# A change to a kernel

A Trainium2 kernel in raw Bass. Each change is traced through the code before it is run; then its result is given, and at the end why.

## The inputs

The reference program's inputs, by name, type and shape:

~~~text
x: float32 [128, 128, 256]
adj: float32 [128, 128, 128]
L0_gnn_W_t: float32 [256, 256]
L0_gnn_b_t: float32 [256]
L0_gnn_W_h: float32 [256, 256]
L0_gnn_theta: float32 [256, 256]
L1_gnn_w_se: float32 [3, 256]
L1_gnn_b_se: float32 [3]
L1_gnn_conv1_w: float32 [256, 256, 1]
L1_gnn_bn1_g: float32 [256]
L1_gnn_bn1_b: float32 [256]
L1_gnn_bn1_m: float32 [256]
L1_gnn_bn1_v: float32 [256]
L1_gnn_conv2_w: float32 [256, 256, 17]
L1_gnn_bn2_g: float32 [256]
L1_gnn_bn2_b: float32 [256]
L1_gnn_bn2_m: float32 [256]
L1_gnn_bn2_v: float32 [256]
L1_gnn_w_msg: float32 [256, 256]
L1_gnn_b_msg: float32 [256]
L1_gnn_w_ih: float32 [768, 512]
L1_gnn_b_ih: float32 [768]
L1_gnn_w_hh: float32 [768, 256]
L1_gnn_b_hh: float32 [768]
~~~

## The kernel

This version passes the check below. Parts that the changes do not touch are left out, as marked.

~~~python
from contextlib import ExitStack
import numpy as np
import concourse.bass as bass
from concourse import mybir
F32 = mybir.dt.float32
F32R = mybir.dt.float32r
ALU = mybir.AluOpType
ACT = mybir.ActivationFunctionType
P = 128
D = 256
KD = D // P
EPS = 1e-5
TAPS = 17
L = P + TAPS // 2
SLOTS = L // 2
REST = (L - P) // 2
CW = 64
CHUNKS = D // CW
def reached(eng, sem, count):
    if isinstance(count, int) and count <= 0:
        return
    eng.wait_ge(sem, count)
def pipeline(eng, units, stages, step, peeled=0, unroll=2):
# ... lines 24 to 32 left out
def written_out(units, stages, step, unroll, lead=0):
    for i in range(-lead, units + stages - 1):
        step(i, i % unroll, i // unroll, lambda s, i=i: 0 <= i - s < units)
def kept(keep):
    half = KD * D
    w_h = keep[:, 0:half].rearrange("p (c o) -> p c o", c=KD).bitcast(F32R)
    w_l = keep[:, half:2 * half].rearrange("p (c o) -> p c o", c=KD).bitcast(F32R)
    shift_rows = keep[:, 2 * half:3 * half].rearrange("p (b d) -> p b d", b=2).bitcast(F32R)
# ... lines 41 to 47 stand in the diff
    RING = 4
    PIECES = 4
    PL = L // PIECES
    TB = 4
    TC = 2 * TAPS * TB * 4 * P // P
    LEAD = TB
    with ExitStack() as ctx:
        def sb(name, shape, dt=F32):
            return ctx.enter_context(nc.sbuf_tensor("a_" + name, shape, dt))
# ... lines 57 to 62 stand in the diff
        bt_raw = sb("bt_raw", [P, D])
        bt_hr = sb("bt_hr", [P, D], F32R)
        bt_h = sb("bt_h", [P, D])
        bt_l = sb("bt_l", [P, D])
        bt_rows = sb("bt_rows", [P, 2, D], F32R)
        ones0 = sb("ones0", [P, P])
        ones = sb("ones", [P, P], F32R)
# ... lines 70 to 76 stand in the diff
        scale = sb("scale", [P, KD])
        mscale = sb("mscale", [P, KD])
        shift = sb("shift", [P, KD])
        diag = sb("diag", [P, 2, KD, P])
        shift_h = sb("shift_h", [P, D], F32R)
        shift_l = sb("shift_l", [P, D])
# ... lines 83 to 88 stand in the diff
        xh = sb("xh", [P, 2, KD, 2 * P], F32R)
        xl = sb("xl", [P, 2, KD, 2 * P], F32R)
# ... lines 91 to 104 left out
        stats = sb("stats", [P, 2, 6])
        eps = sb("eps", [P, 2])
# ... lines 107 to 113 stand in the diff
        tr = sb("tr", [P, TC])
        th = sb("th", [P, TC], F32R)
        tl = sb("tl", [P, TC], F32R)
        gs = sb("gs", [ROWS, RING, 4, P], F32R)
        ps_hh = ctx.enter_context(nc.psum_tensor("a_ps_hh", [P, 4, 2 * D], F32))
        ps_g = ctx.enter_context(nc.psum_tensor("a_ps_g", [P, 2, D], F32))
# ... lines 120 to 126 stand in the diff
        s_wl = sem("weights_low")
        s_in = [sem(f"x_adj_loaded{b}") for b in range(RING)]
        s_xn = [sem(f"x_nodes_loaded{b}") for b in range(RING)]
# ... lines 130 to 151 left out
        s_k = sem("constants_set")
        s_ve = sem("var_eps_done")
# ... lines 154 to 160 stand in the diff
        s_ts = sem("taps_stored")
        s_gs = [sem(f"taps_stacked{b}") for b in range(RING)]
        s_gm = sem("spectra_made")
        s_gw = sem("spectra_copied")
        s_cw = sem("spectrum_weights_loaded")
        s_cn = sem("normalisation_steps")
        s_rs = sem("normalisation_rsqrt")
        s_bc = sem("normalisation_on_all_partitions")
        s_ch = sem("spectrum_weights_high")
        s_cl = sem("spectrum_weights_low")
        block = ctx.enter_context(nc.Block())
        STAGES = 8
        UNROLL = 16
        assert pairs == KD * (D // 8) and UNROLL * 8 == 2 * CW
        def taps_live(i):
# ... lines 176 to 190 stand in the diff
                    reached(sp, s_al, i - RING + 1)
                    sp.dma_start(xt[:, r], x_t[:, :, bass.ts(i, 2 * P)]).then_inc(s_in[r], 16)
                    sp.dma_start(at[:, r], adj_t[:, bass.ts(i, 2 * P)].rearrange("p (b m) -> p b m", b=2)).then_inc(s_in[r], 16)
                if ahead(0) and tn % TB == 0:
                    m = t // TB
                    here = taps[bass.ds(m, 1)]
                    reached(sp, s_tl, m)
                    sp.dma_start(tr[:, :], here.rearrange("o p c -> (o p) c")).then_inc(s_tr, 16)
                if live(4):
                    p = i - 4
                    reached(sp, s_res, p - RING + 1)
                    sp.dma_start(xn[:, n % RING], x_n[:, bass.ts(p, 2 * D)].rearrange("p (b d) -> p b d", b=2)).then_inc(s_xn[n % RING], 16)
# ... lines 203 to 217 left out
                if 0 <= piece < PIECES and ahead(10 + piece):
                    q = t - 10 - piece
                    half = q % 16 // 8
# ... lines 221 to 227 stand in the diff
                if live(9):
# ... lines 229 to 245 stand in the diff
                t, tn, tk = i + LEAD, (i + LEAD) % UNROLL, (i + LEAD) // UNROLL
                ahead = taps_live(i)
                p2 = i - 2
                def f_high(b):
# ... lines 250 to 253 left out
                    nc.scalar.activation(fh[:, u, b], ps_hh[:, 2 * u + b, 0:D], ACT.Copy, scale=roots[:, u, b:b + 1])
                def spectra_out(q, c):
                    at_step = q % 16
                    half, first = at_step // 8, at_step % 8 * 8 + 2 * c
                    if first == 0:
                        reached(act, s_spec[half], q // 16 * 16 * PIECES)
# ... lines 260 to 275 stand in the diff
                    reached(act, s_ex, p)
                    nc.scalar.activation(below[:, :, :], mix[:, u], ACT.Relu, scale=-1.0).then_inc(s_below, 1)
# ... lines 278 to 280 left out
                if live(1):
# ... lines 282 to 285 left out
                    nc.scalar.activation(xh[:, v], xt[:, r], ACT.Copy).then_inc(s_xh, 1)
                if ahead(7):
                    spectra_out(t - 7, 3)
                if live(1):
                    p = i - 1
# ... lines 291 to 296 stand in the diff
                    spectra_out(t - 6, 0)
                if ahead(1) and tn % TB == 1:
# ... lines 299 to 301 left out
                    nc.scalar.activation(th[:, :], tr[:, :], ACT.Copy).then_inc(s_th, 1)
                if live(2):
                    f_high(1)
                    reached(act, s_mix, p2 - 1)
                    nc.scalar.activation(het[:, u], ps_hh[:, 2 * u:2 * u + 2, D:2 * D], ACT.Copy).then_inc(s_het, 1)
                if ahead(6):
                    spectra_out(t - 6, 1)
                if live(7):
                    p = i - 7
                    reached(act, s_xp, p + 1)
                    reached(act, s_out[v], (p - v) * 8)
                    nc.scalar.activation(x1t[:, v], ps_t[:, :, :], ACT.Copy).then_inc(s_x1t, 1)
                if live(2):
                    reached(act, s_gp, p2 + 1)
# ... lines 316 to 321 stand in the diff
            nc.gpsimd.memset(ones0[:, :], 1.0).then_inc(s_k, 1)
            nc.gpsimd.memset(ident[:, :], 0.0).then_inc(s_k, 1)
            nc.gpsimd.memset(neg_half[:, :], -0.5).then_inc(s_k, 1)
            nc.gpsimd.memset(eps[:, :], EPS).then_inc(s_k, 1)
            pool.wait_ge(s_k, 4)
            nc.gpsimd.affine_select(out=ident[:, :], in_=ident[:, :], compare_op=ALU.not_equal, fill=1.0,
                                    base=0, pattern=[[-1, P]], channel_multiplier=1).then_inc(s_k, 1)
# ... lines 329 to 335 stand in the diff
                    if live(2):
                        reached(pool, s_dege, i - 1)
# ... lines 338 to 344 left out
                if live(1):
# ... lines 346 to 348 left out
                    nc.gpsimd.tensor_tensor(xl[:, v], xt[:, (n - 1) % RING], xh[:, v].bitcast(F32), ALU.subtract).then_inc(s_xl, 1)
                if live(4):
# ... lines 351 to 354 left out
                    nc.gpsimd.tensor_tensor(res[:, u], ex[:, :, :], xn[:, n % RING], ALU.add).then_inc(s_res, 1)
                if live(1):
                    p = i - 1
                    reached(pool, s_ah, p + 1)
                    reached(pool, s_hom, p - 1)
                    nc.gpsimd.tensor_tensor(al[:, v], at[:, (n - 1) % RING], ah[:, v].bitcast(F32), ALU.subtract).then_inc(s_al, 1)
# ... lines 361 to 413 stand in the diff
                    nc.vector.tensor_scalar(sums_eps[:, u, 0:2], ps_deg[:, :, 0], 1e-6, None, ALU.add).then_inc(s_dege, 1)
                if live(5):
                    reached(dve, s_x1, p5 - 1)
                    reached(dve, s_res, p5 + 1)
                    nc.vector.scalar_tensor_tensor(y[:, v], mix[:, v], 0.0, res[:, v], ALU.max, ALU.add).then_inc(s_y, 1)
# ... lines 419 to 423 left out
                    dve.wait_ge(s_wh, 3)
# ... lines 425 to 436 left out
                if live(5):
                    reached(dve, s_mv, p5 + 1)
                    reached(dve, s_root, p5 + 3)
                    nc.vector.scalar_tensor_tensor(sums_eps[:, v, 2:4], mv[:, v, :, 1], 1.0, eps[:, :], ALU.mult, ALU.add).then_inc(s_ve, 1)
                if live(3):
# ... lines 442 to 444 left out
                    nc.vector.scalar_tensor_tensor(gd[:, :, :], ps_g[:, :, :], 1.0, diff[:, :, :], ALU.add, ALU.mult).then_inc(s_gd, 1)
                    reached(dve, s_y, p3 - 1)
                    reached(dve, s_gd, p3 + 1)
                    nc.vector.scalar_tensor_tensor(mix[:, v], gd[:, :, :], 0.5, ps_hh[:, 2 * v:2 * v + 2, D:2 * D],
                                                   ALU.mult, ALU.add).then_inc(s_mix, 1)
# ... lines 450 to 463 left out
                if ahead(1) and tn % TB == 1:
                    m = t // TB
                    reached(dve, s_th, m + 1)
                    reached(dve, s_ts, 48 * m)
                    nc.vector.tensor_tensor(tl[:, :], tr[:, :], th[:, :].bitcast(F32), ALU.subtract).then_inc(s_tl, 1)
# ... lines 469 to 476 stand in the diff
                v = 1 - u
                t, tn, tk = i + LEAD, (i + LEAD) % UNROLL, (i + LEAD) // UNROLL
                ahead = taps_live(i)
                p2 = i - 2
                terms = [(xx, ww, c) for c in range(KD) for xx, ww in ((xl, w_hi), (xh, w_lo), (xh, w_hi))]
                def spectra(q, c):
# ... lines 483 to 488 stand in the diff
                    if b == 0:
                        reached(pe, s_xl, p2 + 1)
# ... lines 491 to 520 left out
                if live(7):
# ... lines 522 to 524 left out
                    reached(pe, s_dege, p2 + 1 if live(2) else pairs)
                    for b in range(2):
# ... lines 527 to 532 stand in the diff
                    for b in range(2):
                        for o, (xx, ww, c) in enumerate(terms):
                            last = nc.tensor.matmul(ps_g[:, b], xx[:, u, c, b * P:b * P + P], ww[:, c, 2 * D:3 * D],
                                                    start=False, stop=(b == 1 and o == len(terms) - 1))
# ... lines 537 to 554 stand in the diff
    RING = 4
    stored = 4 * KD * CHUNKS // 2
    with ExitStack() as ctx:
        def sb(name, shape, dt=F32):
            return ctx.enter_context(nc.sbuf_tensor("s_" + name, shape, dt))
# ... lines 560 to 566 stand in the diff
        hl = sb("hl", [P, 2, B, D], F32R)
# ... lines 568 to 574 stand in the diff
        s_hh = sem("conv1_high")
        s_hl = sem("conv1_low")
        s_f = sem("spectrum_done")
        s_fr = sem("spectrum_rest_copied")
        s_xs = sem("spectrum_summed")
        block = ctx.enter_context(nc.Block())
# ... lines 581 to 587 stand in the diff
            for u in range(2):
                sp.wait_ge(s_spec[u], 16 * stored)
            for pair in range(PAIRS):
                load_filters(sp, w, w_spec, s_w, pair, 2 * pair)
        @block.gpsimd
        def _(pool):
            def step(i, u, k, live):
                if live(1):
                    p, r = i - 1, (u - 1) % RING
                    reached(pool, s_xh, p + 1)
                    reached(pool, s_c1, p - 1)
                    nc.gpsimd.tensor_tensor(xl[:, (u - 1) % 2], x[:, r], xh[:, (u - 1) % 2].bitcast(F32), ALU.subtract).then_inc(s_xl, 1)
            pipeline(pool, units, 5, step, unroll=RING)
        @block.scalar
        def _(act):
            def step(i, u, k, live):
                if live(4):
                    p = i - 4
                    for b in range(B):
                        reached(act, s_f, B * p + b + 1)
                        reached(act, s_xs, B * (p - 1) + b + 1)
                        nc.scalar.activation(rest[:, b], ps_f[:, b, :, L:2 * L], ACT.Copy).then_inc(s_fr, 1)
                if live(1):
                    p, r = i - 1, (u - 1) % RING
                    at_block = k if r <= u else k - 1
                    reached(act, s_x[r], (at_block + 1) * 16)
                    reached(act, s_c1, p - 1)
                    nc.scalar.activation(xh[:, (u - 1) % 2], x[:, r], ACT.Copy).then_inc(s_xh, 1)
                if live(2):
                    p, r = i - 2, (u - 2) % RING
                    reached(act, s_c1, p + 1)
                    reached(act, s_f, B * (p - 1))
                    nc.scalar.activation(hh[:, u % 2], ps_c[:, r], ACT.Relu).then_inc(s_hh, 1)
            pipeline(act, units, 5, step, unroll=RING)
        @block.vector
        def _(dve):
            def step(i, u, k, live):
                if live(4):
                    p = i - 4
# ... lines 627 to 632 stand in the diff
                                                ps_f[:, b, :, 0:L], rest[:, b], ALU.add).then_inc(s_xs, 1)
                if live(2):
                    p, r = i - 2, (u - 2) % RING
                    reached(dve, s_hh, p + 1)
                    reached(dve, s_f, B * (p - 1))
                    nc.vector.scalar_tensor_tensor(hl[:, u % 2], ps_c[:, r], 0.0, hh[:, u % 2].bitcast(F32), ALU.max, ALU.subtract).then_inc(s_hl, 1)
            pipeline(dve, units, 5, step, unroll=RING)
        @block.tensor
        def _(pe):
            def step(i, u, k, live):
                if live(2):
                    p, r, v = i - 2, (u - 2) % RING, u % 2
                    reached(pe, s_xl, p + 1)
                    reached(pe, s_hl, p - RING + 1)
                    nc.tensor.matmul(ps_c[:, r].rearrange("p b d -> p (b d)"), ones,
                                     shift_rows.rearrange("p b d -> p (b d)"), start=True, stop=False)
                    for b in range(B):
                        nodes = slice(b * P, b * P + P)
                        passes = [q for c in range(KD) for q in ((xl, w_h, c), (xh, w_l, c), (xh, w_h, c))]
                        for t, (xx, ww, c) in enumerate(passes):
                            last = nc.tensor.matmul(ps_c[:, r, b], xx[:, v, c, nodes], ww[:, c], start=False,
                                                    stop=(b == B - 1 and t == len(passes) - 1))
                    last.then_inc(s_c1, 1)
                if live(3):
                    p, v = i - 3, (u - 3) % 2
                    reached(pe, s_hl, p + 1)
                    for b in range(B):
                        reached(pe, s_xs, B * (p - 1) + b + 1)
                        for c in range(KD):
                            nc.tensor.matmul(ps_f[:, b, c, 0:2 * L], hh[:, v, b, c * P:c * P + P], f.rearrange("p s d -> p (s d)"), start=True, stop=False)
# ... lines 663 to 669 stand in the diff
        def sb(name, shape, dt=F32):
            return ctx.enter_context(nc.sbuf_tensor("m_" + name, shape, dt))
        def sem(name):
# ... lines 673 to 679 stand in the diff
        s_hi = sem("x_then_filters_high")
        s_wl = sem("filters_low")
        s_m = sem("products_done")
        s_yc = sem("products_copied")
        s_ys = sem("real_part_subtracted")
        s_yh = sem("rest_high")
        s_yl = sem("rest_low")
        s_out = sem("y_stored")
        s_rest = [sem("rest_stored0"), sem("rest_stored1")]
        block = ctx.enter_context(nc.Block())
# ... lines 690 to 692 left out
        def place(s):
            return x_spec[:, :, bass.ds(s, 1)].rearrange("p c o r g -> p c (o r g)")
        def is_rest(s):
            return isinstance(s, int) and s < REST
        @block.sync
        def _(sp):
            def step(i, u, k, live):
                if u % 2 == 0 and live(0) and not (isinstance(i, int) and i < 2 * PAIRS):
                    reached(sp, s_wl, i - 2 * PAIRS + 2)
                    load_filters(sp, w, w_spec, s_w, u // 2 % PAIRS, i)
                if live(7):
                    s = i - 7
                    if is_rest(s):
                        reached(sp, s_yl, s + 1)
                        for part, rows in enumerate((yh, yl)):
                            sp.dma_start(y_rest[part, :, 2 * s:2 * s + 2], rows[:, s % 2].bitcast(F32)).then_inc(s_rest[s % 2], 16)
                    else:
                        reached(sp, s_ys, s)
                        sp.dma_start(y_spec[bass.ds(2 * s - 2 * REST, 2)].rearrange("d g c -> g d c"), place(s)).then_inc(s_out, 16)
            pipeline(sp, SLOTS, STAGES + 4, step, unroll=UNROLL)
            sp.wait_ge(s_out, 16 * (SLOTS - REST))
            for u in range(2):
                sp.wait_ge(s_rest[u], 16 * REST)
        @block.scalar
        def _(act):
            def step(i, u, k, live):
                if live(1):
                    s, n, v = i - 1, (u - 1) % UNROLL, (u - 1) % SPLIT
                    b = n // 2 % PAIRS
                    at_block = k if n < u else k - 1
                    reached(act, s_m, s - SPLIT + 1)
                    nc.scalar.activation(xh[:, v], x_spec[:, :, bass.ds(s, 1)].rearrange("p c o r g -> p c (o r) g"), ACT.Copy).then_inc(s_hi, 1)
                    reached(act, s_w[b], (at_block * (UNROLL // (2 * PAIRS)) + n // (2 * PAIRS) + 1) * 16)
                    nc.scalar.activation(wh[:, v], w[:, b, :, :, n % 2], ACT.Copy).then_inc(s_hi, 1)
                if live(3):
                    s, b = i - 3, (u - 3) % BUFS
                    if not is_rest(s):
# ... lines 730 to 742 stand in the diff
                if live(1):
                    s, n, v = i - 1, (u - 1) % UNROLL, (u - 1) % SPLIT
                    reached(dve, s_hi, 2 * s + 1)
                    reached(dve, s_m, s - SPLIT + 1)
                    nc.vector.tensor_tensor(xl[:, v], x_spec[:, :, bass.ds(s, 1)].rearrange("p c o r g -> p c (o r) g"),
                                            xh[:, v].bitcast(F32), ALU.subtract)
                    reached(dve, s_hi, 2 * s + 2)
                    nc.vector.tensor_tensor(wl[:, v], w[:, n // 2 % PAIRS, :, :, n % 2], wh[:, v].bitcast(F32), ALU.subtract).then_inc(s_wl, 1)
                if live(3):
                    s, b = i - 3, (u - 3) % BUFS
# ... lines 753 to 762 stand in the diff
            def three_passes(out, part, v, filters, start, stop):
                for c in range(KD):
                    for t, (xx, ww) in enumerate(((xl, wh), (xh, wl), (xh, wh))):
# ... lines 766 to 769 left out
            def step(i, u, k, live):
                if live(2):
                    s, b, v = i - 2, (u - 2) % BUFS, (u - 2) % SPLIT
                    reached(pe, s_wl, s + 1)
                    if isinstance(s, int) and s == BUFS:
                        pe.wait_ge(s_yc, 1)
# ... lines 776 to 785 left out
def phase_c(nc, G, x1_t, y_spec, y_rest, dft_i, dft_r, bn2, masks, adj_t, w_ih, w_hh, w_ms, b_ih, b_hh, b_msg, b_se, form, y_n):
    B = 4
    T = B * P
# ... lines 789 to 792 left out
    with ExitStack() as ctx:
        def sb(name, shape, dt=F32):
            return ctx.enter_context(nc.sbuf_tensor("c_" + name, shape, dt))
        def sem(name):
            return ctx.enter_context(nc.semaphore("c_" + name))
# ... lines 798 to 820 left out
        RR = 3 * B * 2 * REST
# ... lines 822 to 828 left out
        mk = sb("mk", [P, 5])
        yf = sb("yf", [P, 2, B, D])
        yr = sb("yr", [RR, 2, D], F32R)
        yh = sb("yh", [P, B, D], F32R)
        yl = sb("yl", [P, B, D], F32R)
# ... lines 834 to 836 left out
        xh = sb("xh", [P, 2, KD, T], F32R)
# ... lines 838 to 869 left out
        s_w = sem("message_weights_loaded")
        s_wg = [sem("w_hh_loaded"), sem("w_ih_loaded")]
        s_b = sem("biases_loaded")
        s_wh = sem("weights_high")
        s_wl = sem("weights_low")
        s_c = sem("constants")
        s_c1 = sem("constants_first_step")
        s_k = sem("constants_set")
        s_x = [sem("x1_loaded0"), sem("x1_loaded1")]
# ... lines 879 to 887 left out
        s_yh = sem("y_high")
        s_yl = sem("y_low")
# ... lines 890 to 894 left out
        s_ch = sem("xconv_high")
        s_cl = sem("xconv_low")
# ... lines 897 to 934 left out
        s_out = sem("output_stored")
# ... lines 936 to 938 left out
        block = ctx.enter_context(nc.Block())
# ... lines 940 to 942 left out
        def _(sp):
            sp.dma_start(wm_raw[:, :, :], w_ms).then_inc(s_w, 16)
# ... lines 945 to 952 left out
            def step(i, u, k, live):
                if live(0):
                    g = i
                    reached(sp, s_xl, g - 1)
                    sp.dma_start(x1[:, u], x1_t[:, :, bass.ts(g, T)]).then_inc(s_x[u], 16)
                    if isinstance(i, int) and i == 0:
                        rest()
                if live(1):
                    g, v = i - 1, 1 - u
                    reached(sp, s_aa, g - 1)
                    sp.dma_start(at[:, v], adj_t[:, bass.ts(g, T)].rearrange("p (b m) -> p b m", b=B)).then_inc(s_at[v], 16)
# ... lines 964 to 966 left out
                    for row, part in enumerate((0, 1, 0)):
                        rows = slice(row * (RR // 3), (row + 1) * (RR // 3))
# ... lines 969 to 981 left out
        def _(act):
# ... lines 983 to 1074 left out
        def _(pool):
            nc.gpsimd.memset(ident[:, :], 0.0).then_inc(s_k, 1)
            nc.gpsimd.memset(neg_half[:, :], -0.5).then_inc(s_k, 1)
            nc.gpsimd.memset(left[:, :, 1:3, 0:NS].bitcast(F32), 1.0).then_inc(s_k, 1)
            nc.gpsimd.memset(left[:, :, 0, 0:NS].bitcast(F32), 0.0).then_inc(s_k, 1)
            nc.gpsimd.memset(right[:, :, 0:3:2, NS:2 * NS].bitcast(F32), 1.0).then_inc(s_k, 1)
            nc.gpsimd.memset(right[:, :, 1, NS:2 * NS].bitcast(F32), 0.0).then_inc(s_k, 1)
            pool.wait_ge(s_k, 6)
            nc.gpsimd.affine_select(out=ident[:, :], in_=ident[:, :], compare_op=ALU.not_equal, fill=1.0,
                                    base=0, pattern=[[-1, P]], channel_multiplier=1).then_inc(s_k, 1)
            pool.wait_ge(s_n2c, 1)
            nc.gpsimd.tensor_tensor(rs2[:, :], ve2[:, :], neg_half[:, 0:KD], ALU.pow).then_inc(s_rs2, 1)
            def step(i, u, k, live):
                if live(4):
                    go = i - 4
                    reached(pool, s_ve, go + 1)
                    reached(pool, s_yo, B * go)
                    nc.gpsimd.tensor_tensor(rstd[:, :], var_eps[:, :], neg_half[:, :], ALU.pow).then_inc(s_rstd, 1)
            pipeline(pool, groups, 5, step)
        @block.vector
        def _(dve):
            dve.wait_ge(s_wh, 1)
            nc.vector.tensor_tensor(wm_l[:, :, :], wm_raw[:, :, :], wm_h[:, :, :].bitcast(F32), ALU.subtract).then_inc(s_wl, 1)
            def constants():
                dve.wait_ge(s_b, 112)
                nc.vector.tensor_tensor(bsum[:, :, :], bi[:, 0:2, :], bh[:, 0:2, :], ALU.add).then_inc(s_c1, 1)
                dve.wait_ge(s_c1, 1)
                nc.vector.tensor_scalar(brz[:, :, :], bsum[:, :, :], 0.5, None, ALU.mult).then_inc(s_c, 1)
# ... lines 1103 to 1182 left out
            def step(i, u, k, live):
# ... lines 1184 to 1257 left out
                if live(1):
# ... lines 1259 to 1263 left out
                    nc.vector.tensor_tensor(yl[:, :, :], yf[:, w], yh[:, :, :].bitcast(F32), ALU.subtract).then_inc(s_yl, 1)
            pipeline(dve, groups, 5, step)
        @block.tensor
        def _(pe):
            pe.wait_ge(s_wl, 1)
            pe.wait_ge(s_k, 7)
# ... lines 1270 to 1303 left out
            def step(i, u, k, live):
# ... lines 1305 to 1308 left out
                if isinstance(i, int) and i == 3:
                    pe.wait_ge(s_wl, 3)
# ... lines 1311 to 1384 left out
def similarity_factors():
    rows = np.zeros((4, 3, 9, 4), np.float32)
# ... lines 1387 to 1389 left out
def masks():
# ... lines 1391 to 1401 left out
def transforms():
    nodes = spectrum(np.arange(P))
    taps = spectrum(TAPS // 2 - np.arange(TAPS))
# ... lines 1405 to 1414 left out
def kernel(**inputs):
# ... lines 1416 to 1419 left out
    G = x.shape[0]
# ... lines 1421 to 1426 left out
    nodes, taps, back, over = transforms()
# ... lines 1428 to 1433 left out
        "w_c1": tiles(a["L1_gnn_conv1_w"][:, :, 0]),
# ... lines 1435 to 1456 left out
    x1_t = nc.dram_tensor("x1_t", (P, KD, G * P), F32, kind="Internal").ap()
    taps_s = nc.dram_tensor("taps_s", (16, 3, 2 * TAPS * 2048), F32, kind="Internal").ap()
    w_spec = nc.dram_tensor("w_spec", (KD * CHUNKS, P, L, CW), F32, kind="Internal").ap()
    y_spec = nc.dram_tensor("y_spec", (P, G, D), F32, kind="Internal").ap()
    y_rest = nc.dram_tensor("y_rest", (2, G, 2 * REST, D), F32, kind="Internal").ap()
    y_n = nc.dram_tensor("out_y", (P, G * D), F32, kind="ExternalOutput").ap()
    with ExitStack() as ctx:
# ... lines 1464 to 1475 stand in the diff
    return r.results[0]["out_y"].reshape(P, G, D).transpose(1, 0, 2)
~~~

## The check

Each version is built for the chip and then run in the instruction-level simulator with its race detector on. The run must end, and the outputs must be finite and agree with the reference within bounds. A version can fail by a data race, a semaphore race, a deadlock, NaN or inf, wrong values, a read of memory that it has not written, or a refusal by the build. The simulator fills memory that was never written with NaN and refuses most reads of bytes that still belong to an earlier tile. The race detector takes semaphore waits and drains, with what follows from them, as order. Queue order serves between TensorE's matmuls and transposes, except in the row-tile case below; on another engine it does not order a compute instruction's write after an earlier compute instruction's read, whatever the distance. It also counts as data races, when nothing orders them, two engines on one PSUM bank and 32-partition quadrant, reads included; two matmuls from different row tiles of one tiling mode into one bank and quadrant; and two Pool instructions in which different Q7 cores both read or both write the same 16 partitions, the cores being counted from each operand's start partition. A wait on an engine's compute instruction covers its earlier compute instructions. Most reads of SBUF or PSUM bytes last written under another tensor's name are refused, padding included.

## Change 1, to the kernel above

~~~diff
--- before.py
+++ after.py
@@ -41,7 +41,7 @@
     f = keep[:, 3 * half:3 * half + 2 * L].rearrange("p (s l) -> p s l", s=2).bitcast(F32R)
     ones = keep[:, 3 * half + 2 * L:3 * half + 2 * L + P].bitcast(F32R)
     return w_h, w_l, shift_rows, f, ones
-def phase_a(nc, G, x_n, x_t, adj_t, w0, b_t, masks, x1_t, taps, taps_s, dft_w, w_spec, w_c1, bn1, dft_f, keep, s_spec):
+def phase_a(nc, G, x_n, x_t, adj_t, w0, b_t, masks, x1_t, taps, taps_s, dft_w, w_spec, w_c1, bn1, dft_f, keep, s_spec, s_out, first_x, s_x):
     pairs = G // 2
     ROWS = 3 * 2 * TAPS
     GW = 2 * L
@@ -57,6 +57,7 @@
         def sem(name):
             return ctx.enter_context(nc.semaphore("a_" + name))
         spec = sb("spec", [P, 2, L, CW])
+        x1t = sb("x1t", [P, 2, KD, 2 * P])
         w_raw = sb("w_raw", [P, KD, 3 * D])
         w_hi = sb("w_hi", [P, KD, 3 * D], F32R)
         w_lo = sb("w_lo", [P, KD, 3 * D], F32R)
@@ -70,7 +71,6 @@
         ident = sb("ident", [P, P])
         mk = sb("mk", [P, 5])
         c_raw = sb("c_raw", [P, KD, D])
-        c_scaled = sb("c_scaled", [P, KD, D])
         bn = sb("bn", [P, 4, KD])
         ve = sb("ve", [P, KD])
         rs = sb("rs", [P, KD])
@@ -83,6 +83,7 @@
         shift_m = sb("shift_m", [P, D])
         f_raw = sb("f_raw", [P, L])
         c_h, c_l, shift_rows, f, ones_kept = kept(keep)
+        rows = diag.rearrange("p s c n -> p s (c n)")
         xt = sb("xt", [P, RING, KD, 2 * P])
         at = sb("at", [P, RING, 2, P])
         xn = sb("xn", [P, RING, 2, D])
@@ -107,7 +108,6 @@
         mv = sb("mv", [P, 2, 2, 2])
         neg_half = sb("neg_half", [P, 4])
         x1 = sb("x1", [P, 2, 2, D])
-        x1t = sb("x1t", [P, 2, KD, 2 * P])
         dw_raw = sb("dw_raw", [ROWS, GW])
         dw_hi = sb("dw_hi", [ROWS, GW], F32R)
         dw = sb("dw", [ROWS, GW], F32R)
@@ -120,7 +120,6 @@
         ps_hom = ctx.enter_context(nc.psum_tensor("a_ps_hom", [P, 2, D], F32))
         ps_t = ctx.enter_context(nc.psum_tensor("a_ps_t", [P, KD, 2 * P], F32))
         ps_w = ctx.enter_context(nc.psum_tensor("a_ps_w", [P, 2 * D], F32))
-        ps_scale, ps_shift = ps_w[:, 0:D], ps_w[:, D:2 * D]
         ps_deg = ps_t[:, 0, 0:4].rearrange("p (b two) -> p b two", b=2)
         s_w = sem("weights_loaded")
         s_wh = sem("weights_high")
@@ -154,7 +153,6 @@
         s_x1 = sem("x1_done")
         s_xp = sem("transposed")
         s_x1t = sem("x1t_copied")
-        s_out = [sem("x1t_stored0"), sem("x1t_stored1")]
         s_tr = sem("taps_loaded")
         s_th = sem("taps_high")
         s_tl = sem("taps_low")
@@ -176,15 +174,18 @@
             return lambda s: 0 <= i + LEAD - s < pairs
         @block.sync
         def _(sp):
-            sp.dma_start(w_raw[:, :, :], w0).then_inc(s_w, 16)
-            sp.dma_start(bt_raw[:, :], b_t.partition_broadcast(P)).then_inc(s_w, 16)
-            sp.dma_start(mk[:, :], masks).then_inc(s_w, 16)
-            sp.dma_start(dw_raw[:, :], dft_w).then_inc(s_w, 16)
+            def constants():
+                sp.dma_start(w_raw[:, :, :], w0).then_inc(s_w, 16)
+                sp.dma_start(bt_raw[:, :], b_t.partition_broadcast(P)).then_inc(s_w, 16)
+                sp.dma_start(mk[:, :], masks).then_inc(s_w, 16)
+                sp.dma_start(dw_raw[:, :], dft_w).then_inc(s_w, 16)
             def step(i, n, k, live):
                 u = n % 2
                 v = 1 - u
                 t, tn, tk = i + LEAD, (i + LEAD) % UNROLL, (i + LEAD) // UNROLL
                 ahead = taps_live(i)
+                if i == 0:
+                    constants()
                 if live(0):
                     r = n % RING
                     reached(sp, s_xl, i - RING + 1)
@@ -221,7 +222,7 @@
                     reached(sp, s_gw, 4 * (q + 1))
                     sp.dma_start(w_spec[bass.ds(2 * tk - 2 + half, 1), :, piece * PL:piece * PL + PL].rearrange("o p d c -> (o p) d c"),
                                  spec[:, half, piece * PL:piece * PL + PL]).then_inc(s_spec[half], 16)
-                if i == pairs - 8:
+                if i == 8:
                     sp.dma_start(bn[:, :, :], bn1).then_inc(s_cw, 16)
                     sp.dma_start(c_raw[:, :, :], w_c1).then_inc(s_cw, 16)
                     sp.dma_start(f_raw[:, :], dft_f).then_inc(s_cw, 16)
@@ -229,17 +230,20 @@
                     p = i - 9
                     reached(sp, s_x1t, p + 1)
                     sp.dma_start(x1_t[:, :, bass.ts(p, 2 * P)], x1t[:, v]).then_inc(s_out[v], 16)
+                    if i == pairs + 4:
+                        for b in range(RING):
+                            sp.dma_start(first_x[:, b], x1_t[:, :, bass.ts(b, 2 * P)]).then_inc(s_x[b], 16)
             written_out(pairs, 10 + PIECES, step, UNROLL, LEAD)
-            for u in range(2):
-                sp.wait_ge(s_out[u], 16 * (pairs // 2))
         @block.scalar
         def _(act):
-            act.wait_ge(s_w, 64)
-            nc.scalar.activation(w_hi[:, :, :], w_raw[:, :, :], ACT.Copy).then_inc(s_wh, 1)
-            nc.scalar.activation(bt_hr[:, :], bt_raw[:, :], ACT.Copy).then_inc(s_wh, 1)
-            nc.scalar.activation(dw_hi[:, :], dw_raw[:, :], ACT.Copy).then_inc(s_wh, 1)
-            act.wait_ge(s_k, 3)
-            nc.scalar.activation(ones[:, :], ones0[:, :], ACT.Copy).then_inc(s_wh, 1)
+            def constants():
+                act.wait_ge(s_w, 64)
+                nc.scalar.activation(w_hi[:, :, :], w_raw[:, :, :], ACT.Copy).then_inc(s_wh, 1)
+                act.wait_ge(s_k, 3)
+                nc.scalar.activation(ones[:, :], ones0[:, :], ACT.Copy).then_inc(s_wh, 1)
+            def more_constants():
+                nc.scalar.activation(dw_hi[:, :], dw_raw[:, :], ACT.Copy).then_inc(s_wh, 1)
+                nc.scalar.activation(bt_hr[:, :], bt_raw[:, :], ACT.Copy).then_inc(s_wh, 1)
             def step(i, n, k, live):
                 u = n % 2
                 v = 1 - u
@@ -260,16 +264,17 @@
                     reached(act, s_gm, 4 * q + c + 1)
                     nc.scalar.activation(spec[:, half, :, first:first + 2], ps_w[:, 0:GW].rearrange("p (d j) -> p d j", j=2),
                                          ACT.Copy).then_inc(s_gw, 1)
-                if i == pairs - 2:
-                    act.wait_ge(s_cw, 48)
+                if i == 0:
+                    constants()
+                if i == 18:
+                    act.wait_ge(s_ch, 1)
+                    nc.scalar.activation(shift_h[:, :], rows[:, 1], ACT.Copy).then_inc(s_ch, 1)
+                if i == 20:
+                    act.wait_ge(s_cn, 8)
+                    nc.scalar.activation(c_h, c_raw[:, :, :], ACT.Copy).then_inc(s_ch, 1)
+                if i == 22:
                     nc.scalar.activation(f[:, 0], f_raw[:, :], ACT.Copy).then_inc(s_ch, 1)
                     nc.scalar.activation(ones_kept, ones0[:, :], ACT.Copy)
-                if i == pairs + 4:
-                    act.wait_ge(s_bc, 1)
-                    nc.scalar.activation(shift_h[:, :], ps_shift, ACT.Copy).then_inc(s_ch, 1)
-                if i == pairs + 5:
-                    act.wait_ge(s_cn, 9)
-                    nc.scalar.activation(c_h, c_scaled[:, :, :], ACT.Copy).then_inc(s_ch, 1)
                 if live(4):
                     p = i - 4
                     reached(act, s_mix, p + 1)
@@ -291,6 +296,8 @@
                     r = (n - 1) % RING
                     reached(act, s_hom, p - 1)
                     nc.scalar.activation(ah[:, v], at[:, r], ACT.Copy).then_inc(s_ah, 1)
+                if i == 1:
+                    more_constants()
                 if live(2):
                     f_high(0)
                 if ahead(6):
@@ -316,6 +323,9 @@
                     nc.scalar.activation(ps_g[:, :, :], ps_g[:, :, :], ACT.Tanh, scale=0.5).then_inc(s_gate, 1)
                 if ahead(6):
                     spectra_out(t - 6, 2)
+                if i == 17:
+                    act.wait_ge(s_bc, 1)
+                    nc.scalar.activation(rows.rearrange("p s d -> p (s d)"), ps_w[:, 0:2 * D], ACT.Copy).then_inc(s_ch, 1)
             written_out(pairs, STAGES, step, UNROLL, LEAD)
         @block.gpsimd
         def _(pool):
@@ -329,7 +339,7 @@
             def step(i, n, k, live):
                 u = n % 2
                 v = 1 - u
-                if i == pairs - 2:
+                if i == 13:
                     pool.wait_ge(s_cn, 1)
                     nc.gpsimd.tensor_tensor(rs[:, :], ve[:, :], neg_half[:, 0:KD], ALU.pow).then_inc(s_rs, 1)
                 if live(2) or live(6):
@@ -361,53 +371,66 @@
             written_out(pairs, STAGES, step, UNROLL, LEAD)
         @block.vector
         def _(dve):
-            dve.wait_ge(s_k, 4)
-            dve.wait_ge(s_wh, 3)
-            nc.vector.tensor_tensor(w_lo[:, :, :], w_raw[:, :, :], w_hi[:, :, :].bitcast(F32), ALU.subtract).then_inc(s_wl, 1)
-            nc.vector.scalar_tensor_tensor(dw[:, :], dw_hi[:, :].bitcast(F32), mk[0:ROWS, 3:4], dw_raw[:, :],
-                                           ALU.mult, ALU.add).then_inc(s_wl, 1)
-            nc.vector.tensor_tensor(bt_l[:, :], bt_raw[:, :], bt_hr[:, :].bitcast(F32), ALU.subtract).then_inc(s_wl, 1)
-            nc.vector.tensor_scalar(bt_h[:, :], bt_hr[:, :].bitcast(F32), mk[:, 0:1], None, ALU.mult).then_inc(s_wl, 1)
-            dve.wait_ge(s_wl, 4)
-            for b in range(2):
-                nc.vector.scalar_tensor_tensor(bt_rows[:, b], bt_l[:, :], mk[:, 1:2], bt_h[:, :], ALU.mult, ALU.add).then_inc(s_wl, 1)
+            def constants():
+                dve.wait_ge(s_k, 4)
+                dve.wait_ge(s_wh, 1)
+                nc.vector.tensor_tensor(w_lo[:, :, :], w_raw[:, :, :], w_hi[:, :, :].bitcast(F32), ALU.subtract).then_inc(s_wl, 1)
+            def more_constants():
+                dve.wait_ge(s_wh, 4)
+                nc.vector.scalar_tensor_tensor(dw[:, :], dw_hi[:, :].bitcast(F32), mk[0:ROWS, 3:4], dw_raw[:, :],
+                                               ALU.mult, ALU.add).then_inc(s_wl, 1)
+                nc.vector.tensor_tensor(bt_l[:, :], bt_raw[:, :], bt_hr[:, :].bitcast(F32), ALU.subtract).then_inc(s_wl, 1)
+                nc.vector.tensor_scalar(bt_h[:, :], bt_hr[:, :].bitcast(F32), mk[:, 0:1], None, ALU.mult).then_inc(s_wl, 1)
+                dve.wait_ge(s_wl, 4)
+                for b in range(2):
+                    nc.vector.scalar_tensor_tensor(bt_rows[:, b], bt_l[:, :], mk[:, 1:2], bt_h[:, :], ALU.mult, ALU.add).then_inc(s_wl, 1)
             def step(i, n, k, live):
                 u = n % 2
                 v = 1 - u
                 t, tn, tk = i + LEAD, (i + LEAD) % UNROLL, (i + LEAD) // UNROLL
                 ahead = taps_live(i)
                 p2, p3, p5, p6 = i - 2, i - 3, i - 5, i - 6
-                if i == pairs - 3:
+                if i == 0:
+                    constants()
+                if i == 1:
+                    more_constants()
+                if i == 12:
                     dve.wait_ge(s_cw, 48)
                     nc.vector.tensor_scalar(ve[:, :], bn[:, 3], EPS, None, ALU.add).then_inc(s_cn, 1)
-                if i == pairs:
+                if i == 14:
                     dve.wait_ge(s_rs, 1)
                     nc.vector.tensor_tensor(scale[:, :], bn[:, 0], rs[:, :], ALU.mult).then_inc(s_cn, 1)
                     dve.wait_ge(s_cn, 2)
                     nc.vector.tensor_tensor(mscale[:, :], bn[:, 2], scale[:, :], ALU.mult).then_inc(s_cn, 1)
                     for c in range(KD):
                         nc.vector.tensor_scalar(diag[:, 0, c], ident[:, :], scale[:, c:c + 1], None, ALU.mult).then_inc(s_cn, 1)
-                    dve.wait_ge(s_cn, 3)
+                if i == 15:
+                    dve.wait_ge(s_cn, 5)
                     nc.vector.tensor_tensor(shift[:, :], bn[:, 1], mscale[:, :], ALU.subtract).then_inc(s_cn, 1)
                     dve.wait_ge(s_cn, 6)
                     for c in range(KD):
                         last = nc.vector.tensor_scalar(diag[:, 1, c], ident[:, :], shift[:, c:c + 1], None, ALU.mult)
                     last.then_inc(s_cn, 1)
+                if i == 19:
                     dve.wait_ge(s_ch, 1)
+                    for c in range(KD):
+                        last = nc.vector.tensor_tensor(c_raw[:, c], c_raw[:, c], rows[:, 0], ALU.mult)
+                    last.then_inc(s_cn, 1)
+                if i == 20:
+                    dve.wait_ge(s_ch, 2)
+                    nc.vector.tensor_tensor(shift_l[:, :], rows[:, 1], shift_h[:, :].bitcast(F32), ALU.subtract).then_inc(s_cn, 1)
+                if i == 21:
+                    dve.wait_ge(s_ch, 3)
+                    nc.vector.tensor_tensor(c_l, c_raw[:, :, :], c_h.bitcast(F32), ALU.subtract).then_inc(s_cl, 1)
+                if i == 23:
+                    dve.wait_ge(s_ch, 4)
                     nc.vector.tensor_tensor(f[:, 1], f_raw[:, :], f[:, 0].bitcast(F32), ALU.subtract).then_inc(s_cl, 1)
-                if i == pairs + 4:
-                    dve.wait_ge(s_ch, 2)
-                    nc.vector.tensor_tensor(shift_l[:, :], ps_shift, shift_h[:, :].bitcast(F32), ALU.subtract).then_inc(s_cn, 1)
-                    for c in range(KD):
-                        last = nc.vector.tensor_tensor(c_scaled[:, c], c_raw[:, c], ps_scale, ALU.mult)
-                    last.then_inc(s_cn, 1)
+                if i == 24:
                     nc.vector.tensor_scalar(shift_m[:, :], shift_h[:, :].bitcast(F32), mk[:, 0:1], None, ALU.mult).then_inc(s_cn, 1)
-                if i == pairs + 5:
+                if i == 25:
                     dve.wait_ge(s_cn, 10)
                     for b in range(2):
                         nc.vector.scalar_tensor_tensor(shift_rows[:, b], shift_l[:, :], mk[:, 1:2], shift_m[:, :], ALU.mult, ALU.add).then_inc(s_cl, 1)
-                    dve.wait_ge(s_ch, 3)
-                    nc.vector.tensor_tensor(c_l, c_scaled[:, :, :], c_h.bitcast(F32), ALU.subtract).then_inc(s_cl, 1)
                 if live(2):
                     reached(dve, s_deg, p2 + 1)
                     reached(dve, s_root, p2 - 1)
@@ -469,8 +492,8 @@
             written_out(pairs, STAGES, step, UNROLL, LEAD)
         @block.tensor
         def _(pe):
-            pe.wait_ge(s_wl, 6)
-            pe.wait_ge(s_wh, 4)
+            pe.wait_ge(s_wl, 1)
+            pe.wait_ge(s_wh, 2)
             pe.wait_ge(s_k, 5)
             def step(i, n, k, live):
                 u = n % 2
@@ -483,6 +506,10 @@
                     r = q % RING
                     if c == 0:
                         reached(pe, s_gs[r], 16 * (q // RING + 1))
+                    if q == 0 and c == 0:
+                        pe.wait_ge(s_wl, 2)
+                    if t == 18 + LEAD and c == 3:
+                        pe.wait_ge(s_ch, 1)
                     reached(pe, s_gw, 4 * q + c)
                     nc.tensor.matmul(ps_w[:, 0:GW], gs[:, r, c], dw[:, :], start=True, stop=True).then_inc(s_gm, 1)
                 def project(b):
@@ -527,6 +554,8 @@
                         for c in range(KD):
                             last = nc.tensor.transpose(ps_t[:, c, b * P:b * P + P], x1[:, v, b, c * P:c * P + P], ident[:, :])
                     last.then_inc(s_xp, 1)
+                if i == 2:
+                    pe.wait_ge(s_wl, 6)
                 if live(2):
                     reached(pe, s_gd, p2)
                     nc.tensor.matmul(ps_g.rearrange("p b d -> p (b d)"), ones[:, :], bt_rows.rearrange("p b d -> p (b d)"), start=True, stop=False)
@@ -537,18 +566,18 @@
                     last.then_inc(s_gp, 1)
                 if ahead(6):
                     spectra(t - 6, 2)
-                if i == pairs + 3:
-                    pe.wait_ge(s_gw, 4 * pairs)
+                if i == 17:
+                    pe.wait_ge(s_gw, 4 * (t - 6) + 3)
                     pe.wait_ge(s_cn, 7)
-                    nc.tensor.matmul(ps_scale, ones0[:, :], diag[:, 0].rearrange("p c n -> p (c n)"), start=True, stop=True)
-                    nc.tensor.matmul(ps_shift, ones0[:, :], diag[:, 1].rearrange("p c n -> p (c n)"), start=True, stop=True).then_inc(s_bc, 1)
+                    nc.tensor.matmul(ps_w[:, 0:D], ones0[:, :], diag[:, 0].rearrange("p c n -> p (c n)"), start=True, stop=True)
+                    nc.tensor.matmul(ps_w[:, D:2 * D], ones0[:, :], diag[:, 1].rearrange("p c n -> p (c n)"), start=True, stop=True).then_inc(s_bc, 1)
             written_out(pairs, STAGES, step, UNROLL, LEAD)
 PAIRS = 3
 def load_filters(sp, w, w_spec, s_w, buffer, slot):
     sp.dma_start(w[:, buffer].rearrange("p t q s r c -> p (t q) (s r c)"),
                  w_spec.rearrange("n p d c -> p n d c")[:, :, bass.ds(2 * slot, 4)].rearrange("p n d c -> p n (d c)")
                  ).then_inc(s_w[buffer], 16)
-def phase_spectrum(nc, G, x1_t, keep, x_spec, s_spec, w, w_spec, s_w):
+def phase_spectrum(nc, G, x1_t, keep, x_spec, s_spec, s_out, x, s_x, w, w_spec, s_w):
     B = 2
     T = B * P
     units = G // B
@@ -560,7 +589,6 @@
         def sem(name):
             return ctx.enter_context(nc.semaphore("s_" + name))
         w_h, w_l, shift_rows, f, ones = kept(keep)
-        x = sb("x", [P, RING, KD, T])
         xh = sb("xh", [P, 2, KD, T], F32R)
         xl = sb("xl", [P, 2, KD, T], F32R)
         hh = sb("hh", [P, 2, B, D], F32R)
@@ -568,7 +596,6 @@
         rest = sb("rest", [P, B, KD, L])
         ps_c = ctx.enter_context(nc.psum_tensor("s_ps_c", [P, RING, B, D], F32))
         ps_f = ctx.enter_context(nc.psum_tensor("s_ps_f", [P, B, KD, 2 * D], F32))
-        s_x = [sem(f"x1_loaded{b}") for b in range(RING)]
         s_xh = sem("x1_high")
         s_xl = sem("x1_low")
         s_c1 = sem("conv1_done")
@@ -581,7 +608,10 @@
         @block.sync
         def _(sp):
             def step(i, u, k, live):
-                if live(0):
+                if isinstance(i, int) and i == RING:
+                    for half in range(2):
+                        sp.wait_ge(s_out[half], 16 * (units // 2))
+                if live(0) and not (isinstance(i, int) and i < RING):
                     reached(sp, s_xl, i - RING + 1)
                     sp.dma_start(x[:, u], x1_t[:, :, bass.ts(i, T)]).then_inc(s_x[u], 16)
             pipeline(sp, units, 5, step, unroll=RING)
@@ -627,6 +657,7 @@
                     if isinstance(i, int) and i == 4:
                         for half in range(2):
                             dve.wait_ge(s_spec[half], 16 * stored)
+                            dve.wait_ge(s_out[half], 16 * (units // 2))
                     for b in range(B):
                         reached(dve, s_fr, B * p + b + 1)
                         nc.vector.tensor_tensor(x_spec.rearrange("p c s r g -> p g c (s r)")[:, bass.ds(B * p + b, 1)].rearrange("p o c d -> p (o c) d"),
@@ -663,7 +694,7 @@
                             last = nc.tensor.matmul(ps_f[:, b, c, 0:L], hl[:, v, b, c * P:c * P + P], f[:, 0], start=False, stop=True)
                         last.then_inc(s_f, 1)
             pipeline(pe, units, 5, step, unroll=RING)
-def phase_product(nc, G, x_spec, w, w_spec, y_spec, y_rest, keep, s_w):
+def phase_product(nc, G, x_spec, w, w_spec, y_spec, y_rest, keep, x_place, s_w):
     BUFS = 4
     SPLIT = 3
     with ExitStack() as ctx:
@@ -673,7 +704,7 @@
             return ctx.enter_context(nc.semaphore("m_" + name))
         wh = sb("wh", [P, SPLIT, KD, CHUNKS, 2, CW], F32R)
         wl = sb("wl", [P, SPLIT, KD, CHUNKS, 2, CW], F32R)
-        xh = sb("xh", [P, SPLIT, KD, 2, G], F32R)
+        xh = x_place.rearrange("p b c t -> p (b c t)")[:, 0:SPLIT * KD * 2 * G].rearrange("p (v c r g) -> p v c r g", v=SPLIT, c=KD, r=2).bitcast(F32R)
         xl = sb("xl", [P, SPLIT, KD, 2, G], F32R)
         yh, yl = (keep[:, n * 4 * D:(n + 1) * 4 * D].rearrange("p (b r d) -> p b r d", b=2, r=2).bitcast(F32R) for n in range(2))
         ps = ctx.enter_context(nc.psum_tensor("m_ps", [P, BUFS, 2, 2, D], F32))
@@ -730,13 +761,17 @@
                         act.wait_ge(s_yl, REST - 1)
                     reached(act, s_m, s + 1)
                     nc.scalar.activation(place(s), ps[:, b, 0], ACT.Copy).then_inc(s_yc, 1)
-                if live(3) and is_rest(i - 3):
-                    s = i - 3
-                    reached(act, s_yc, s + 1)
+                if live(5) and is_rest(i - 5):
+                    s = i - 5
                     reached(act, s_ys, s)
                     reached(act, s_rest[s % 2], 32 * (s // 2))
                     nc.scalar.activation(yh[:, s % 2], place(s), ACT.Copy).then_inc(s_yh, 1)
             pipeline(act, SLOTS, STAGES, step, unroll=UNROLL)
+        @block.gpsimd
+        def _(pool):
+            for s in range(REST):
+                pool.wait_ge(s_yh, s + 1)
+                nc.gpsimd.tensor_tensor(yl[:, s % 2], place(s), yh[:, s % 2].bitcast(F32), ALU.subtract).then_inc(s_yl, 1)
         @block.vector
         def _(dve):
             def step(i, u, k, live):
@@ -753,10 +788,6 @@
                     if not (isinstance(s, int) and s == 0):
                         reached(dve, s_yc, s + 1)
                         nc.vector.tensor_tensor(place(s)[:, 0], place(s)[:, 0], ps[:, b, 1, 0], ALU.subtract).then_inc(s_ys, 1)
-                if live(3) and is_rest(i - 3):
-                    s = i - 3
-                    reached(dve, s_yh, s + 1)
-                    nc.vector.tensor_tensor(yl[:, s % 2], place(s), yh[:, s % 2].bitcast(F32), ALU.subtract).then_inc(s_yl, 1)
             pipeline(dve, SLOTS, STAGES, step, unroll=UNROLL)
         @block.tensor
         def _(pe):
@@ -1464,12 +1495,15 @@
         keep = ctx.enter_context(nc.sbuf_tensor("keep", [P, 8 * D], F32))
         s_spec = [ctx.enter_context(nc.semaphore(f"spectra_stored{half}")) for half in range(2)]
         s_w = [ctx.enter_context(nc.semaphore(f"filters_loaded{b}")) for b in range(PAIRS)]
+        s_out = [ctx.enter_context(nc.semaphore(f"x1t_stored{u}")) for u in range(2)]
+        x = ctx.enter_context(nc.sbuf_tensor("s_x", [P, 4, KD, 2 * P], F32))
+        s_x = [ctx.enter_context(nc.semaphore(f"x1_loaded{b}")) for b in range(4)]
         phase_a(nc, G, d["x_n"], d["x_t"], d["adj_t"], d["w0"], d["b_t"], d["masks"], x1_t, d["taps"], taps_s, d["dft_w"], w_spec,
-                d["w_c1"], d["bn1"], d["dft_f"], keep, s_spec)
+                d["w_c1"], d["bn1"], d["dft_f"], keep, s_spec, s_out, x, s_x)
         x_spec = ctx.enter_context(nc.sbuf_tensor("x_spec", [P, KD, SLOTS, 2, G], F32))
         w = ctx.enter_context(nc.sbuf_tensor("m_w", [P, PAIRS, KD, CHUNKS, 2, 2, CW], F32))
-        phase_spectrum(nc, G, x1_t, keep, x_spec, s_spec, w, w_spec, s_w)
-        phase_product(nc, G, x_spec, w, w_spec, y_spec, y_rest, keep, s_w)
+        phase_spectrum(nc, G, x1_t, keep, x_spec, s_spec, s_out, x, s_x, w, w_spec, s_w)
+        phase_product(nc, G, x_spec, w, w_spec, y_spec, y_rest, keep, x, s_w)
     phase_c(nc, G, x1_t, y_spec, y_rest, d["dft_i"], d["dft_r"], d["bn2"], d["masks"], d["adj_t"], d["w_ih"], d["w_hh"], d["w_ms"],
             d["b_ih"], d["b_hh"], d["b_msg"], d["b_se"], d["form"], y_n)
     r = run_bass_kernel_spmd(nc, [arrays], core_ids=[0])
~~~

### Trace

1. Hunks in order.
 - `phase_a` signature gains `s_out, first_x, s_x`. `x1t` moves up, `c_scaled` goes, and `rows` views `diag`.
 - `ps_scale`/`ps_shift` and the local `s_out` go.
 - SP: constants move to `i == 0`, the `bn`/`c_raw`/`f_raw` loads to `i == 8`. Four loads of `first_x` come at `i == pairs + 4`, and the final `s_out` waits go.
 - ACT: constants are split over steps 0 and 1, and the normalisation moves to steps 17, 18, 20 and 22.
 - Pool `rs` moves to step 13. DVE constants go to steps 0 and 1, normalisation to steps 12 to 25.
 - PE: smaller opening waits, later `s_wl`/`s_ch` waits, broadcast into `ps_w` at `i == 17`.
 - `phase_spectrum`: `x` and `s_x` come from outside, the first four loads are skipped, and `s_out` waits are added on SP and DVE.
 - `phase_product`: `xh` becomes a view of `x_place`. The ACT write of `yh` moves from `live(3)` to `live(5)` without its `s_yc` wait, and the `yl` subtraction moves from DVE to Pool.
 - `kernel`: outer `s_out`, `x`, `s_x`.

2. Constants, `s_wh` and `s_wl`. ACT increments `s_wh` for w_hi 1, ones 2, dw_hi 3, bt_hr 4. DVE w_lo waits for 1, and its second part waits for 4. `s_wl` runs w_lo 1, dw 2, bt_l 3, bt_h 4, bt_rows 5 and 6. PE waits 1 before the steps, 2 before the first spectrum product (`q == 0 and c == 0`, step 2), and 6 at `i == 2` before `bt_rows`. PE's `s_wh` wait of 2 covers w_hi and ones. The steps from -4 to -1 carry only tap work. The counts close.

3. Can the ACT and DVE constants wait on each other? ACT's `more_constants` contains no wait. ACT's `constants` waits for `s_w` 64, which SP issues at its step 0, and for `s_k` 3. Neither depends on a DVE step. This closes.

4. Normalisation counts on `s_cn`: ve 1, scale 2, mscale 3, diag[0] 4 and 5, shift 6, diag[1] 7, c_raw 8, shift_l 9, shift_m 10. PE waits for 7 at step 17. ACT copies both halves of `ps_w` into `rows` after `s_bc` (`s_ch` 1). `diag` is being overwritten there, and its PE readers are done when `s_bc` is 1. DVE step 19 waits for `s_ch` 1. ACT step 18 makes `s_ch` 2, step 20 waits for `s_cn` 8 and makes 3, and step 22 makes 4. DVE steps 20, 21 and 23 wait for 2, 3 and 4. DVE step 25 waits for 10.

5. Is `ps_w` overwritten by PE before ACT's copy? At i = 17, t = 21, so PE has issued `spectra(t - 6, 2)` for q = 15 and waits for `s_gw` 4*15 + 3 = 63. The next user is `spectra(t - 7, 3)` at t = 22, q = 15, c = 3. The printed guard names `t == 18 + LEAD and c == 3`, and 18 + 4 = 22. That closes the bank.

6. `first_x`. At i = 68, p = 59, SP has waited for `s_x1t` 60. ACT's copies for p = 58 and 59 waited for `s_out[v] >= (p - v) * 8`, which are 464 and 464, i.e. 29 full stores of each parity. Stores 0 to 3 have therefore landed before the reads. The Trainium skill says a later DMA may rely only on the full completion count; all 29 stores are counted in full and only they could have been issued by then. `s_x[b]` reaches 16, which ACT's first wait in `phase_spectrum` takes. SP then waits for `s_out` 16 * 32 = 512 at i = 4 before loading block 4, which matches 64 stores in two parities.

7. `xh` in the product lies on `x`: 3*2*2*128 = 1536 columns, inside 4*2*256 = 2048. The readers of `x` belong to the earlier block, and `xh` is written by ACT under this name before it is read. This closes on what is printed.

8. `yh` and `yl` in the product. L = 136, so REST = (136 - 128) // 2 = 4, and slots 0 to 3 are rest slots. ACT now writes `yh` for slot s at step i = s + 5: slot 0 at 5, 1 at 6, 2 at 7, 3 at 8. Pool waits `s_yh, s + 1`, subtracts, and raises `s_yl` to s + 1. SP stores after `s_yl` s + 1, at its step s + 7. PSUM is not an operand of the Pool instruction, since `place(s)` lies in SBUF `x_spec`, so the operand is legal.

9. The dropped `reached(act, s_yc, s + 1)`. For s of 1 to 3, `s_ys >= s` follows a DVE subtraction that waited for `s_yc` s + 1. For s = 0, `s_ys` 0 is no wait, so ACT reads `place(0)` at step 5 after its own write at step 3. Is any other path present? Besides the filter loads in `s_w`, which SP issued in the earlier block, ACT has waited only for `s_m` 3 by then. The third product needs `s_wl` 3, and DVE makes that from `s_hi` 5 and 6, raised before the write of `place(0)`. Only queue order and the instructions between them (the xh and wh copies, places 1 and 2) separate the two. This is a possible read-after-write race. The Trainium skill measures staleness between consecutive dependent instructions and says one intervening DVE op removes it; it does not say how this distance counts on ScalarE. It remains open.

10. Which waits in the ACT step depend on the moved block? Inside `if live(3):`, under `if not is_rest(s):`, stands `act.wait_ge(s_yl, REST - 1)`, a wait for 3. It comes before the `live(5)` block of the same step.
 - i = 3: place(0).
 - i = 4: place(1).
 - i = 5: place(2), then yh slot 0, `s_yh` 1.
 - i = 6: place(3), then yh slot 1, `s_yh` 2.
 - i = 7: s = 4, `is_rest(4)` is false, so ACT waits for `s_yl >= 3`.

 `s_yl` has one producer, Pool. Its third increment needs `pool.wait_ge(s_yh, 3)`. The third `s_yh` increment is ACT's copy for slot 2, in the `live(5)` block of step 7, behind the wait. Pool can bring `s_yl` only to 2.

11. Can the cycle be escaped? ACT's queue is strict FIFO by the Trainium skill, so the later copy cannot overtake. No other printed line raises `s_yh` or `s_yl`. The former order put slot 2's copy at step 5 and slot 3's at step 6, both before the wait of step 7, which is why the constant 3 was reachable. The wait is the direct body of the `is_rest` test, with no hidden line between. An integer i at step 7 is not even needed: `is_rest` of anything that is not an integer is false and leads to the same wait.

12. Consequences for the others. PE fills its four banks and stops for want of `s_yc`, DVE stops at slot 4 on `s_yc` 5, and SP stops on `s_yl` 3. No engine can release ACT.

13. Weighing. The cycle ACT waits `s_yl` 3, Pool waits `s_yh` 3, ACT's copy stands behind its own wait is certain on every schedule. The `place(0)` read at step 5 comes earlier, but whether it counts as unordered at that distance is not settled. The phase A and spectrum moves close. The forecast is a hang in the product phase, with the slot 0 race as the lesser alternative.

Verdict before the run: it deadlocks (chance of passing: 3 in 100).

### Result

The version failed with a data race.

~~~text
RaceCondition: Single-core race (core 0)
READ(x_spec) without proper synchronization with prior op WRITE(x_spec) which is Activation instruction #1120, but this READ is only synchronized with Activation instructions through #1119.
Prior Instruction I-11477 : ACT Activation wait:S[m_products_done]>=1 out=[dt.float32@x_spec_set:[[34816, 128], [17408, 2], [1, 256]]] in=[dt.float32@m_ps_set:[[4096, 128], [1, 512]], 0, 1, 0] func=ActivationFunctionType.Copy  update:S[m_products_copied]++1
Current Instruction I-11490 : ACT Activation out=[dt.float32r@keep_set:[[2048, 128], [1, 512]]] in=[dt.float32@x_spec_set:[[34816, 128], [17408, 2], [1, 256]], 0, 1, 0] func=ActivationFunctionType.Copy  update:S[m_rest_high]++1
~~~

## Trying a fix

Step 9: the READ, #I-11490, is `yh` from `place(0)`; the WRITE, I-11477, is Activation #1120, its `s_yc` increment unwaited, cover ending at #1119. The dropped `s_yc` wait must return. Step 10's `s_yl` cycle remains; putting the `live(5)` block first breaks it with the guard's count intact.

~~~diff
--- before.py
+++ after.py
@@ -756,4 +756,10 @@
                     reached(act, s_w[b], (at_block * (UNROLL // (2 * PAIRS)) + n // (2 * PAIRS) + 1) * 16)
                     nc.scalar.activation(wh[:, v], w[:, b, :, :, n % 2], ACT.Copy).then_inc(s_hi, 1)
+                if live(5) and is_rest(i - 5):
+                    s = i - 5
+                    reached(act, s_yc, s + 1)
+                    reached(act, s_ys, s)
+                    reached(act, s_rest[s % 2], 32 * (s // 2))
+                    nc.scalar.activation(yh[:, s % 2], place(s), ACT.Copy).then_inc(s_yh, 1)
                 if live(3):
                     s, b = i - 3, (u - 3) % BUFS
@@ -762,9 +768,4 @@
                     reached(act, s_m, s + 1)
                     nc.scalar.activation(place(s), ps[:, b, 0], ACT.Copy).then_inc(s_yc, 1)
-                if live(5) and is_rest(i - 5):
-                    s = i - 5
-                    reached(act, s_ys, s)
-                    reached(act, s_rest[s % 2], 32 * (s // 2))
-                    nc.scalar.activation(yh[:, s % 2], place(s), ACT.Copy).then_inc(s_yh, 1)
             pipeline(act, SLOTS, STAGES, step, unroll=UNROLL)
         @block.gpsimd
~~~

`s_yc` 1 was raised at step 3, so the wait at step 5 orders the read. At step 7 the slot 2 copy now precedes the `s_yl` 3 wait; it needs `s_ys` 2 and `s_rest[0]` 32, both from slots already finished or stored by SP independently. Slot 3 at step 8 must still be a plain integer step in the left-out `pipeline`, which is likely. A later hidden fault is the main remaining risk. Chance of passing: 85 in 100.

The patched version passed the check.

The patched version, not run on a chip, passes with the completion wait restored and no hang at step 7. It cures both faults and keeps the `live(5)` delay and Pool's subtraction. The new wait adds nothing for slots 1 to 3, and at step 7 `place(4)` now waits for Pool's subtraction of the slot just copied. The hang was not run alone. The forecast's plain integer at step 8 was a guess at the left-out `pipeline`; the pass bears it out, since Pool waits for `s_yh` 4 and only the slot 3 copy can raise that count.

## Why change 1 failed

The deciding rule comes from the check's text: outside TensorE, only semaphore waits and drains, with what follows from them, order a read after an earlier write of the same engine. Before the change, `reached(act, s_yc, s + 1)` was that wait for slot 0. `s_ys` at count 0 gave nothing in its place.

The hang has its own rule: a wait must not stand, in its engine's queue, before the instruction whose increment its count needs, directly or, as here, through another engine. Before the change the slot 2 copy stood two steps ahead of it.

On a chip this pair is unclear. Six ACT instructions lie between, while the Trainium skill measures staleness for consecutive instructions and names one intervening DVE op as enough.

The trace in hindsight. Step 9 found the exact pair, then left it open by turning to chip staleness. The check decides by semaphore waits and drains, and for compute instructions it takes queue order in their place only between TensorE's matmuls and transposes; that settles it as a race. Step 13 then ranked the hang first, although slot 0 is read at step 5, before `act.wait_ge(s_yl, REST - 1)` first blocks at step 7.

The hang of steps 10 and 11 follows from the printed code, but no run showed it.

Step 12 is wrong that PE stops for want of `s_yc` once four banks are full. At slot 4 it waits for `s_yc` 1, and ACT brings `s_yc` to 4 before it blocks, so that wait does not hold slot 4's product; later bank waits are not printed.

To carry over. When a wait before a same-engine read of that engine's own output is removed, test the remaining waits at index 0, where a count of 0 orders nothing. Rank such a gap by the checker's order rule and by the step that meets it first.
